# A change to a kernel

A Trainium2 kernel in raw Bass for eight cores. Each change is traced through the code before it is run; then its result is given, and at the end why.

## The inputs

From the reference program:

~~~python
kernel_name = 'mk_hybrid_d1_jaxref_r8_25d5ce'
~~~

The reference program's inputs, by name, type and shape, before any split over the cores:

~~~text
L0_attn_a_x: float32 [2, 1024, 128]
L0_attn_a_w_qkv: float32 [8, 16, 48]
L0_attn_a_w_proj: float32 [8, 16, 16]
L0_attn_a_b_proj: float32 [128]
L0_attn_b_ln1_g: float32 [128]
L0_attn_b_ln1_b: float32 [128]
L0_attn_b_w_qkv: float32 [128, 384]
L0_attn_b_b_qkv: float32 [384]
L0_attn_b_w_out: float32 [128, 128]
L0_attn_b_b_out: float32 [128]
L0_attn_b_ln2_g: float32 [128]
L0_attn_b_ln2_b: float32 [128]
L0_attn_b_w1: float32 [128, 512]
L0_attn_b_b1: float32 [512]
L0_attn_b_w2: float32 [512, 128]
L0_attn_b_b2: float32 [128]
L0_ffn_router_w: float32 [8, 128]
L0_ffn_w1: float32 [8, 512, 128]
L0_ffn_b1: float32 [8, 512]
L0_ffn_w2: float32 [8, 128, 512]
L0_ffn_b2: float32 [8, 128]
~~~

## The kernel

This version passes the check below. Parts that the changes do not touch are left out, as marked.

~~~python
from contextlib import ExitStack
import numpy as np
import concourse.bass as bass
from concourse import mybir
F32 = mybir.dt.float32
F32R = mybir.dt.float32r
BF16 = mybir.dt.bfloat16
ALU = mybir.AluOpType
ACT = mybir.ActivationFunctionType
AX = mybir.AxisListType.X
P = 128
B, N, CORES = 2, 1024, 8
OWN = B * N // CORES
BK = 64
TQ = OWN + BK
NT = N // P
H, D = 16, 8
SCALE = float(D) ** -0.5
EPS = 1e-5
PAIRS, QUADS = H // 2, H // 4
E, FF = 8, 512
LATE_EXPERTS = 2
FC = FF // P
WINDOWS = OWN // BK
K_PARTS = (0, 0, 0, 1, 1, 2)
Q_PARTS = (0, 1, 2, 0, 1, 0)
NR = len(K_PARTS)
PAIR_ROWS = 2 * D
STACK = NR * PAIR_ROWS
MAX_PARTS = 2
MAXROWS = slice(STACK, STACK + MAX_PARTS)
OWN_AT = BK
COLS0 = ((0, OWN_AT, P), (1, OWN_AT + P, P), (2, 0, BK))
COLS1 = ((0, 0, P), (1, P, P))
FIRST = dict(ident=P, wk0=STACK, wq0=2 * STACK)
SECOND = dict(wq=2 * P, wk=P, wv=P)
LATER = dict(wpa=P, bpa=P, rw=E, b1e=E * FC, colb=12, maskh=H, hm=2,
             wqkvb=3 * P, bvb=P, bob=P, b2b=P, wob=P, w1b=FF, w2b=FC * P)
HALVES = dict(identb=P, less=P, lessk=2 * STACK, lessq=2 * STACK, selk=3 * STACK, selq=3 * STACK, causal=P, tri=E * E)
SELECTS = dict(selk2=3 * STACK, selq2=3 * STACK, selk3=3 * STACK, selq3=3 * STACK)
LN1G, LN1B, LN2G, LN2B, BQ, BKC, B1C = 0, 1, 2, 3, 4, 5, 6
STEPS = NT
ON_CHIP = 4
THROUGH_DRAM = ((ON_CHIP, PAIRS),)
STACKS_IN = 16 * 6
MAX_AT = ((1, 4, 7, 11, 14), (2, 4, 8, 12, 14))
TURN_AT = (12, 11)
VALUES_AT = ((0, 5, 8, 12), (3, 6, 10, 11))
NORM_AT = 15
AHEAD_OF = ((1, 3), (1, 4), (2, 0), (2, 1), (2, 2))
FIRST_PAIR = {2: [("max", 1, 2)], 3: [("v", 0)], 4: [("max", 1, 3)], 6: [("max", 1, 4)], 8: [("v", 1)],
# ... lines 52 to 74 left out
AHEAD = [("max", 0, 0), ("max", 0, 1), ("all_k", 1), ("all_q",), ("less_k", 1, 0), ("less_k", 1, 1), ("max", 0, 2),
         ("less_q", 1), ("less_k", 2, 0), ("less_k", 2, 1), ("max", 0, 3), ("less_q", 2), ("max", 0, 4),
         ("stack",), ("turn", 0), ("max", 1, 0), ("max", 1, 1)]
MAIN = AHEAD + [x for p in range(PAIRS) for i in range(2 * STEPS) for x in extras(p, i)]
SLOTTED = [x for x in MAIN if x[0] in ("max", "turn", "norm", "kstack", "qstack")]
def slot_of(item):
    return SLOTTED.index(item) % 2
def max_number(p, c):
    return sum(x[0] == "max" for x in SLOTTED[:SLOTTED.index(("max", p, c)) + 1])
def offsets(sizes):
    at, found = 0, {}
    for name, n in sizes.items():
        found[name] = (at, at + n)
        at += n
    return found, at
def build(nc, dram, out):
    with ExitStack() as ctx:
        def sb(name, shape, dt=F32, stack=ctx):
            return stack.enter_context(nc.sbuf_tensor(name, shape, dt))
        sems = {}
        def S(name):
            if name not in sems:
                sems[name] = ctx.enter_context(nc.semaphore(name))
            return sems[name]
        def packed(name, sizes, dt):
            found, total = offsets(sizes)
            whole = sb(name, [P, total], dt)
            return whole, {k: whole[:, a:b] for k, (a, b) in found.items()}
# ... lines 103 to 110 left out
        wpa, bpa, rw, colb, maskh, hm = (c2[k] for k in ("wpa", "bpa", "rw", "colb", "maskh", "hm"))
# ... lines 112 to 117 left out
        SELK, SELQ = ({1: first_sel} | {p: c5[f"{name}{p}"].rearrange("p (s m) -> p s m", s=3) for p in range(2, ON_CHIP)}
# ... lines 119 to 122 left out
        X = sb("X", [P, NT, P])
        XN = sb("XN", [P, NT, P])
        HN = sb("HN", [P, 3, P])
# ... lines 126 to 136 left out
        XT = sb("XT", [P, N])
        WR = [sb(f"WR{j}", [P, 2, FF]) for j in range(2)]
        WH = sb("WH", [P, E, 2, FF], F32R)
        WL = sb("WL", [P, E, 2, FF], F32R)
        with ExitStack() as one:
            KA = sb("KA", [P, PAIRS, N], BF16, one)
            QZ = sb("QZ", [P, PAIRS, 2, TQ], BF16, one)
            QH = sb("QH", [P, PAIRS, 2, BK], BF16, one)
            Vs = sb("Vs", [P, NT, H, D + 1], F32, one)
            OT = sb("OT", [P, QUADS, TQ], F32, one)
# ... lines 147 to 153 left out
            EX = (even, odd)
            mx = sb("mx", [P, 2, 5], F32, one)
            mparts = sb("mparts", [P, 2, 5, MAX_PARTS], BF16, one)
        with ExitStack() as two:
            XH = sb("XH", [P, TQ], F32R, two)
            XL = sb("XL", [P, TQ], F32R, two)
            CB = sb("CB", [P, E, TQ], F32, two)
            L = sb("L", [P, 3, E], F32, two)
# ... lines 162 to 172 left out
            with ExitStack() as hidden:
                G = [sb(f"G{j}", [P, FC, TQ], F32, hidden) for j in range(2)]
                GH = [sb(f"GH{j}", [P, FC, TQ], F32R, hidden) for j in range(2)]
                GL = [sb(f"GL{j}", [P, FC, TQ], F32R, hidden) for j in range(2)]
            QF = sb("QF", [P, OWN], F32, two)
            QM = sb("QM", [P, WINDOWS, H, BK], F32, two)
            KT = sb("KT", [P, TQ], F32, two)
            Vb = sb("Vb", [P, WINDOWS, H, 32], F32, two)
            PB = [sb(f"PB{j}", [P, 4, P], F32, two) for j in range(4)]
            PT = [sb(f"PT{j}", [P, 4, P], F32, two) for j in range(4)]
# ... lines 183 to 185 left out
        ps = ctx.enter_context(nc.psum_tensor("ps", [P, 8, 512], F32))
        SB, OB, MB = (0, 1, 2), 3, (4, 6)
        LAST = (6, 5, 7)
        BACK = (0, 6, 3)
        UB, YB, CBB, TB = (0, 1, 2, 3), (4, 5, 6, 7), 6, 7
        REST = slice(ON_CHIP * PAIR_ROWS, P)
        kst = nc.dram_tensor("kst", (3, PAIR_ROWS, PAIRS - ON_CHIP, N), BF16, kind="Internal").ap()
        qst = nc.dram_tensor("qst", (3, PAIR_ROWS, PAIRS - ON_CHIP, 2 * TQ), BF16, kind="Internal").ap()
        block = ctx.enter_context(nc.Block())
        LATE_TURNS = 2 * WINDOWS - 2
        WITH_HALO, ALONE = ((0, P), (1, P), (2, BK)), ((0, P), (1, P))
        NORM_TILES = dict(na=tuple((t, P) for t in range(NT)), n0=WITH_HALO, nb=WITH_HALO,
# ... lines 198 to 202 left out
        def norm_moments(ve, tag, src, i):
            t, n = NORM_TILES[tag][i]
            nc.vector.bn_stats(st[0:n, t, :], src(t, n)).then_inc(S("norm_stats"), 1)
        def norm_aggregate(ve, tag, i):
            t, n = NORM_TILES[tag][i]
            ve.wait_ge(S("norm_stats"), norm_at[tag] + i + 1)
            nc.vector.bn_aggr(mv[0:n, t, :], st[0:n, t, :]).then_inc(S("norm_moments"), 1)
        def norm_apply(ve, tag, x, dst, i, rstd_count):
            t, n = NORM_TILES[tag][i]
            ve.wait_ge(S("norm_rstd"), rstd_count)
            nc.vector.tensor_scalar(dst[0:n, t, :], x[0:n, t, :], mv[0:n, t, 0:1], rstd[0:n, t:t + 1],
                                    ALU.subtract, ALU.mult).then_inc(S(f"{tag}_normed"), 1)
        def of_x(t, n):
            return X[0:n, t, :]
        SUMS = dict(n0=(2, 4, 1), nb=(0, 1, 2), nb2=(0, 1), n1=(4, 5))
        def sums(tag):
            return lambda t, n: ps[0:n, SUMS[tag][t], 0:P]
        def put_residual(tag, src, t, n):
            nc.tensor.matmul(sums(tag)(t, n), ident[0:n, 0:n], src[0:n, t, :], start=True, stop=False, skip_group_check=True)
        def copy_sums(act, tag, dst, done):
            for i, (t, n) in enumerate(NORM_TILES[tag]):
                act.wait_ge(S("norm_stats"), norm_at[tag] + i + 1)
                nc.scalar.activation(dst[0:n, t, :], sums(tag)(t, n), ACT.Copy).then_inc(S(done), 1)
        RSTD_AT = dict(na=0, n0=2, nb=3, nb2=5, n1=6)
        def norm_vector(ve, tag, x, dst, ready, copied):
            tiles = NORM_TILES[tag]
            for i in range(len(tiles)):
                ve.wait_ge(S(ready), i + 1)
                norm_moments(ve, tag, sums(tag), i)
            for i in range(len(tiles)):
                norm_aggregate(ve, tag, i)
            norm_guard(ve, 0, len(tiles), norm_at[tag] + len(tiles), rstd, 1.0, EPS)
            for i in range(len(tiles)):
                ve.wait_ge(S(copied), i + 1)
                norm_apply(ve, tag, x, dst, i, RSTD_AT[tag] + 1)
        def norm_guard(ve, lo, hi, moments, to, scale, eps):
            ve.wait_ge(S("norm_moments"), moments)
            nc.vector.tensor_scalar(to[:, lo:hi], mv[:, lo:hi, 1], scale, eps, ALU.mult, ALU.add).then_inc(S("norm_guarded"), 1)
        def norm_power(g, lo, hi, number, to):
            g.wait_ge(S("norm_guarded"), number)
            nc.gpsimd.tensor_tensor(to[:, lo:hi], to[:, lo:hi], mhalf[:, lo:hi], ALU.pow).then_inc(S("norm_rstd"), 1)
        def keep_warm(n, bank=5):
            for _ in range(n):
                nc.tensor.matmul(ps[:, bank, :], warmth[:, 0:P], warmth[:, :], start=True, stop=True)
        def turn(pe, src, cols, bank, normed):
            for i, (t, at, n) in enumerate(cols):
                pe.wait_ge(S(normed), i + 1)
                last = nc.tensor.transpose(ps[:, bank, at:at + n], src[0:n, t, :], ident[0:n, 0:n])
            return last
        ROUTE_APART = 10
        WEIGHED = {2: (), 3: (), 4: (0, 1), 5: (2, 3), 6: (4, 5), 7: ()}
        BIAS_AT = (1, 1)
        COMBINE_AT = (2, 0)
        def split_weights(ve, e, half):
            ve.wait_ge(S(f"w_in{e % 2}"), 16 * (e // 2 + 1))
            nc.vector.tensor_copy(WH[:, e, half, :], WR[e % 2][:, half, :]).then_inc(S("w_high_late"), 1)
            ve.wait_ge(S("w_high_late"), 2 * (e - E + LATE_EXPERTS) + half + 1)
            nc.vector.tensor_tensor(WL[:, e, half, :], WR[e % 2][:, half, :], WH[:, e, half, :], ALU.subtract)\
              .then_inc(S("w_low_late"), 1)
        class Mixture:
            def __init__(self, m, number, cols, residual, normed, warm):
                self.m, self.r, self.cols, self.residual, self.normed, self.warm = m, number, cols, residual, normed, warm
                self.n = sum(n for _, _, n in cols)
                self.e0 = E * number
            def sem(self, name):
                return S(f"{self.m}_{name}")
            def first_highs(self, e):
                return (E - 1) * self.r + max(e, 1)
            def tensor(self, pe):
                n, e0 = self.n, self.e0
                def up(e):
                    for f in range(FC):
                        w = slice(f * P, (f + 1) * P)
                        if e:
                            pe.wait_ge(S("gelu_out"), FC * (e0 + e - 1) + f + 1)
                        for k, (a, x) in enumerate(((WH, XH), (WL, XH), (WH, XL))):
                            if e == 0 and f == 0 and k == 2:
                                pe.wait_ge(self.sem("xl"), 1)
                            ins = nc.tensor.matmul(ps[:, UB[f], 0:n], a[:, e, 0, w], x[:, 0:n],
                                                   start=(k == 0), stop=(k == 2))
                        ins.then_inc(S("up_done"), 1)
                        if (e, f) == COMBINE_AT:
                            pe.wait_ge(self.sem("weights"), 1)
                            for t, at, k in self.cols:
                                last = nc.tensor.transpose(ps[0:E, TB, at:at + k], comb[0:k, t, :], ident[0:k, 0:k])
                            last.then_inc(self.sem("combT_full"), 1)
                def down(e):
                    if e >= len(YB):
                        pe.wait_ge(S("y_weighed"), e0 + e - len(YB) + 1)
                    if YB[e % len(YB)] == CBB:
                        pe.wait_ge(self.sem("acc0"), 1)
                    y = ps[:, YB[e % len(YB)], 0:n]
                    def product(f, a, g, k):
                        return nc.tensor.matmul(y, a[:, e, 1, f * P:(f + 1) * P], g[e % 2][:, f, 0:n],
                                                start=(f == 0 and k == 0), stop=(f == FC - 1 and k == 2))
                    for half in range(2):
# ... lines 299 to 302 left out
                        if half:
                            pe.wait_ge(S("g_high_second"), e0 + e + 1)
                        elif e == 1:
                            pe.wait_ge(self.sem("g_high_one"), 1)
# ... lines 307 to 309 left out
                        for f in chunks:
                            product(f, WH, GH, 0)
                            product(f, WL, GH, 1)
                        pe.wait_ge(S("g_low"), 2 * (e0 + e) + half + 1)
                        for f in chunks:
                            ins = product(f, WH, GL, 2)
                    ins.then_inc(S("down_done"), 1)
                pe.wait_ge(S(self.residual), len(self.cols))
                for t, at, k in self.cols:
                    last = nc.tensor.transpose(ps[:, YB[0], at:at + k], X[0:k, t, :], ident[0:k, 0:k])
                last.then_inc(S("residual_turned"), 1)
                keep_warm(*self.warm)
                for i, (t, at, k) in enumerate(self.cols):
                    pe.wait_ge(S(self.normed), i + 1)
                    for bank in (CBB, TB):
                        last = nc.tensor.transpose(ps[:, bank, at:at + k], XN[0:k, t, :], ident[0:k, 0:k])
                last.then_inc(self.sem("turned"), 1)
                keep_warm(2)
                pe.wait_ge(self.sem("xt"), 1)
                for t, at, k in self.cols:
                    last = nc.tensor.matmul(ps[0:k, CBB, t * E:(t + 1) * E], XT[:, at:at + k], rw, start=True, stop=True)
                last.then_inc(self.sem("logits"), 1)
                pe.wait_ge(S("w_low"), 4)
                pe.wait_ge(self.sem("xh"), 1)
                up(0)
                for e in range(1, E + 1):
                    if e < E:
                        if self.r == 0 and e < E - LATE_EXPERTS:
                            pe.wait_ge(S("w_low"), 4 * e + 4)
                        elif self.r == 0:
                            pe.wait_ge(S("w_low_late"), 2 * (e - E + LATE_EXPERTS) + 2)
                        up(e)
                    down(e - 1)
                pe.wait_ge(S("gelu_out"), FC * (e0 + E))
                pe.wait_ge(self.sem("acc"), E - 1)
                for t, at, k in self.cols:
                    nc.tensor.matmul(sums("nb")(t, k), acc[:, at:at + k], ident, start=True, stop=False, skip_group_check=True)
                pe.wait_ge(S("y_weighed"), e0 + E)
                for t, at, k in self.cols:
                    nc.tensor.matmul(sums("nb")(t, k), yw[(E - 1) % 2][:, at:at + k], ident, start=False, stop=True,
                                     skip_group_check=True).then_inc(self.sem("y_turned"), 1)
            def scalar(self, act):
# ... lines 352 to 354 left out
                act.wait_ge(self.sem("turned"), 1)
                nc.scalar.activation(XH[:, 0:n], ps[:, TB, 0:n], ACT.Copy).then_inc(self.sem("xh"), 1)
                def gelu(e, f):
                    act.wait_ge(S("up_done"), FC * (e0 + e) + f + 1)
                    if e >= 2 and f == 0:
                        act.wait_ge(S("g_low"), 2 * (e0 + e) - 2)
                    nc.scalar.activation(G[e % 2][:, f, 0:n], ps[:, UB[f], 0:n], ACT.Gelu,
                                         bias=b1e[:, e, f:f + 1]).then_inc(S("gelu_out"), 1)
                def high(e, half):
                    f = 2 * half
                    act.wait_ge(S("gelu_out"), FC * (e0 + e) + f + 2)
                    if e >= 2 or self.r:
                        act.wait_ge(S("down_done"), e0 + e - 1)
                    nc.scalar.activation(GH[e % 2][:, f:f + 2, 0:n], G[e % 2][:, f:f + 2, 0:n], ACT.Copy)\
                      .then_inc(S("g_high_second") if half else self.sem("g_high_one"), 1)
# ... lines 370 to 378 left out
            def vector(self, ve):
                n, e0 = self.n, self.e0
                ve.wait_ge(self.sem("turned"), 1)
                nc.vector.tensor_copy(XT[:, 0:n], ps[:, CBB, 0:n]).then_inc(self.sem("xt"), 1)
                ve.wait_ge(self.sem("xt"), 1)
                ve.wait_ge(self.sem("xh"), 1)
                nc.vector.tensor_tensor(XL[:, 0:n], XT[:, 0:n], XH[:, 0:n], ALU.subtract).then_inc(self.sem("xl"), 1)
                def high(e):
                    if e >= 2:
                        ve.wait_ge(S("down_done"), e0 + e - 1)
                    ve.wait_ge(S("gelu_out"), FC * (e0 + e) + 2)
                    nc.vector.tensor_copy(GH[e % 2][:, 0:2, 0:n], G[e % 2][:, 0:2, 0:n]).then_inc(S("g_high_first"), 1)
                def low(e, half):
                    f = slice(2 * half, 2 * half + 2)
                    if e >= 2:
                        ve.wait_ge(S("down_done"), e0 + e - 1)
                    if half:
                        ve.wait_ge(S("g_high_second"), e0 + e + 1)
                    elif e == 1:
                        ve.wait_ge(self.sem("g_high_one"), 1)
                    else:
                        ve.wait_ge(S("g_high_first"), self.first_highs(e))
                    nc.vector.tensor_tensor(GL[e % 2][:, f, 0:n], G[e % 2][:, f, 0:n], GH[e % 2][:, f, 0:n], ALU.subtract)\
                      .then_inc(S("g_low"), 1)
                def weigh(e):
                    ve.wait_ge(S("down_done"), e0 + e + 1)
                    ve.wait_ge(self.sem("cb_in"), 16)
                    if e >= 2:
                        ve.wait_ge(self.sem("acc"), e - 1)
                    nc.vector.tensor_tensor(yw[e % 2][:, 0:n], ps[:, YB[e % len(YB)], 0:n], CB[:, e, 0:n], ALU.mult)\
                      .then_inc(S("y_weighed"), 1)
                self.route(ve, (lambda: high(0), lambda: low(0, 0)), lambda: low(0, 1))
                low(1, 0)
                low(1, 1)
                for e in range(2, E):
                    high(e)
                    low(e, 0)
                    if e == E - 1:
                        weigh(E - 2)
                    low(e, 1)
                    if e == 2:
                        ve.wait_ge(self.sem("bias_full"), 1)
                        ve.wait_ge(self.sem("xh"), 1)
                        nc.vector.tensor_tensor(acc[:, 0:n], acc[:, 0:n], ps[:, CBB, 0:n], ALU.add).then_inc(self.sem("acc0"), 1)
                    if self.r == 0 and e in (2, 3):
                        split_weights(ve, E - 1, e - 2)
# ... lines 425 to 427 left out
            def route(self, ve, first_half, second_half):
                done = self.sem("route")
                count = [0]
                def step(ins):
                    count[0] += 1
                    ins.then_inc(done, 1)
                    return count[0]
                nt = len(self.cols)
                ve.wait_ge(S("l_clear"), 1)
                ve.wait_ge(self.sem("logits"), 1)
                for t, _, k in self.cols:
                    ins = nc.vector.tensor_copy(L[0:k, t, :], ps[0:k, CBB, t * E:(t + 1) * E])
                filled = step(ins)
                l, tie, beat = L[:, 0:nt, :], ties[:, 0:nt], beats[:, 0:nt]
                mine = l.unsqueeze(3).broadcast_to([P, nt, E, E])
                theirs = l.unsqueeze(2).broadcast_to([P, nt, E, E])
                ve.wait_ge(done, filled)
                tied = step(nc.vector.tensor_tensor(tie, theirs, mine, ALU.is_equal))
                highest = step(nc.vector.tensor_reduce(lmax[:, 0:nt], l, AX, ALU.max))
                beaten = step(nc.vector.tensor_tensor(beat, theirs, mine, ALU.is_gt))
                ve.wait_ge(done, tied)
                lower = step(nc.vector.tensor_tensor(tie, tie, tri.unsqueeze(1).broadcast_to([P, nt, E, E]), ALU.mult))
                ve.wait_ge(done, highest)
                step(nc.vector.tensor_tensor(cres[:, 0:nt, :], l,
                                             lmax[:, 0:nt].unsqueeze(2).broadcast_to([P, nt, E]), ALU.subtract))
                ve.wait_ge(done, lower)
                beaten = step(nc.vector.tensor_tensor(beat, beat, tie, ALU.add))
                first_half[0]()
                ve.wait_ge(done, beaten)
                ranked = step(nc.vector.tensor_reduce(rank[:, 0:nt, :], beat, AX, ALU.add))
                first_half[1]()
                r, c = rank[:, 0:nt, :], comb[:, 0:nt, :]
                ve.wait_ge(done, ranked)
                chosen = step(nc.vector.scalar_tensor_tensor(c, r, 1.0, cres[:, 0:nt, :], ALU.is_equal, ALU.mult))
                ve.wait_ge(done, chosen)
                apart_at = step(nc.vector.tensor_reduce(apart[:, 0:nt], c, AX, ALU.add))
                assert apart_at == ROUTE_APART
                second_half()
                ratio = ratios[:, 0:nt]
                ve.wait_ge(self.sem("exps"), 1)
                total = step(nc.vector.tensor_scalar(lmax[:, 0:nt], ratio, 1.0, None, ALU.add))
                second = step(nc.vector.scalar_tensor_tensor(c, r, 1.0, ratio.unsqueeze(2).broadcast_to([P, nt, E]),
                                                             ALU.is_equal, ALU.mult))
                ve.wait_ge(done, total)
                inverse = step(nc.vector.reciprocal(lmax[:, 0:nt], lmax[:, 0:nt]))
                ve.wait_ge(done, second)
                both = step(nc.vector.scalar_tensor_tensor(c, r, 0.0, c, ALU.is_equal, ALU.add))
                ve.wait_ge(done, inverse)
                ve.wait_ge(done, both)
                nc.vector.tensor_tensor(c, c, lmax[:, 0:nt].unsqueeze(2).broadcast_to([P, nt, E]), ALU.mult)\
                  .then_inc(self.sem("weights"), 1)
            def sync(self, sp):
                combs = nc.dram_tensor(f"{self.m}_combs", (E, self.n), F32, kind="Internal").ap()
                sp.wait_ge(self.sem("combT"), 1)
                sp.dma_start(combs, combT[:, 0:self.n]).then_inc(self.sem("combs_out"), 16)
                sp.wait_ge(self.sem("combs_out"), 16)
                sp.dma_start(CB[:, :, 0:self.n], combs.unsqueeze(0).broadcast_to([P, E, self.n])).then_inc(self.sem("cb_in"), 16)
            def gpsimd(self, g):
                n, nt = self.n, len(self.cols)
                g.wait_ge(self.sem("route"), ROUTE_APART)
                nc.gpsimd.tensor_tensor(ratios[:, 0:nt], euler[:, 0:nt], apart[:, 0:nt], ALU.pow)\
                  .then_inc(self.sem("exps"), 1)
                g.wait_ge(self.sem("acc0"), 1)
                for e in range(E - 1):
                    g.wait_ge(S("y_weighed"), self.e0 + e + 1)
                    if e:
                        g.wait_ge(self.sem("acc"), e)
                    nc.gpsimd.tensor_tensor(acc[:, 0:n], acc[:, 0:n], yw[e % 2][:, 0:n], ALU.add).then_inc(self.sem("acc"), 1)
        mix0 = Mixture("m0", 0, COLS0, "x1", "n0_normed", (3, 5))
        mix1 = Mixture("m1", 1, COLS1, "x3", "n1_normed", (4, 6))
        @block.sync
        def _(sp):
            for i in range(2):
                sp.dma_start(X[:, 4 * i:4 * i + 4, :], dram["x"].rearrange("(t p) c -> p t c", p=P)[:, 4 * i:4 * i + 4, :])\
                  .then_inc(S(f"x_in{i}"), 16)
            sp.dma_start(first[:, :], dram["first"]).then_inc(S("first_in"), 16)
            sp.dma_start(second[:, :], dram["second"]).then_inc(S("second_in"), 16)
            sp.dma_start(halves[:, :], dram["halves"]).then_inc(S("halves_in"), 16)
            sp.dma_start(selects[:, :], dram["selects"]).then_inc(S("selects_in"), 16)
            sp.dma_start(KA[MAXROWS, :, :].rearrange("r a t -> r (a t)"), dram["ones"]).then_inc(S("ones_in"), 16)
            for part in range(3):
                for i in range(2):
                    sp.wait_ge(S(f"k_copied{i}"), part + 1)
                sp.dma_start(kst[part].rearrange("q a t -> a q t"), partk[REST, part, :]).then_inc(S("kst_out"), 16)
                sp.wait_ge(S("q_copied"), part + 1)
                sp.dma_start(qst[part].rearrange("q a n -> a q n"), partq[REST, part, :, :].rearrange("p j t -> p (j t)"))\
                  .then_inc(S("qst_out"), 16)
            sp.wait_ge(S("kst_out"), 3 * 16)
            sp.wait_ge(S("qst_out"), 3 * 16)
            for a, b in THROUGH_DRAM:
                row = 0
                for part, groups in ((0, 3), (1, 2), (2, 1)):
                    rows = PAIR_ROWS * groups
                    sp.dma_start(KA[row:row + rows, a:b, :].rearrange("r a t -> r (a t)"),
                                 kst[part, :, a - ON_CHIP:b - ON_CHIP, :].rearrange("q a t -> q (a t)").unsqueeze(0)
                                 .broadcast_to([groups, PAIR_ROWS, (b - a) * N])).then_inc(S(f"stacks_in{a}"), 16)
                    row += rows
                row = 0
                for parts in (3, 2, 1):
# ... lines 527 to 530 left out
                    row += rows
            sp.wait_ge(S("stacks_in4"), STACKS_IN)
            sp.dma_start(later[:, :], dram["later"]).then_inc(S("later_in"), 16)
            sp.dma_start(b2[:, :], dram["b2"]).then_inc(S("small_in"), 16)
            for e in range(E):
                if e >= 2:
                    sp.wait_ge(S("w_low"), 4 * (e - 1))
                sp.dma_start(WR[e % 2][:, :, :], dram["ffn_w"][e]).then_inc(S(f"w_in{e % 2}"), 16)
            mix0.sync(sp)
            mix1.sync(sp)
            for t in range(2):
                sp.wait_ge(S("m1_x"), t + 1)
                sp.dma_start(out[t * P:(t + 1) * P, :], X[:, t, :]).then_inc(S("stored"), 16)
            sp.wait_ge(S("stored"), 2 * 16)
        @block.gpsimd
        def _(g):
# ... lines 547 to 552 left out
            def split_weights(e):
                g.wait_ge(S(f"w_in{e % 2}"), 16 * (e // 2 + 1))
                for i in range(4):
                    c = (slice(None), i // 2, slice(256 * (i % 2), 256 * (i % 2) + 256))
                    wh, wl, raw = WH[:, e][c], WL[:, e][c], WR[e % 2][c]
                    nc.gpsimd.tensor_copy(wh, raw).then_inc(S("w_high"), 1)
                    g.wait_ge(S("w_high"), 4 * e + i + 1)
                    nc.gpsimd.tensor_tensor(wl, raw, wh, ALU.subtract).then_inc(S("w_low"), 1)
# ... lines 561 to 578 left out
            for w, h in ((1, slice(8, H)), (2, slice(0, H)), (3, slice(0, H))):
                nh = h.stop - h.start
                nc.gpsimd.tensor_tensor(QM[:, w, h, :], QF[:, w * BK:(w + 1) * BK].unsqueeze(1).broadcast_to([P, nh, BK]),
                                        maskh[:, h].unsqueeze(2).broadcast_to([P, nh, BK]), ALU.mult).then_inc(S("qm_late"), 1)
            g.wait_ge(S("hbv_set"), 1)
            g.wait_ge(S("vb_scaled"), 2)
            for w0, w1, bias in ((0, 1, hbv), (1, WINDOWS, bvb)):
                v = Vb[:, w0:w1, :, 0:D]
                nc.gpsimd.tensor_tensor(v, v, bias.rearrange("p (h d) -> p h d", h=H).unsqueeze(1)
                                        .broadcast_to([P, w1 - w0, H, D]), ALU.add).then_inc(S("vb_out"), 1)
            g.wait_ge(S("m0_x"), 2)
            g.wait_ge(S("norm_rstd"), RSTD_AT["nb"] + 2)
# ... lines 591 to 605 left out
        def _(act):
# ... lines 607 to 610 left out
            act.wait_ge(S("na_turned"), 1)
            nc.scalar.activation(XT[:, 0:512], ps[:, 0, :], ACT.Copy).then_inc(S("xt_first"), 1)
            for stage in range(3):
                for i in range(2):
# ... lines 615 to 618 left out
            def k_part(stage, i, ready):
                act.wait_ge(S("k_ready"), ready)
                nc.scalar.activation(partk[:, stage, 512 * i:512 * i + 512], ps[:, i, :], ACT.Copy).then_inc(S(f"k_copied{i}"), 1)
            def q_part(stage):
                act.wait_ge(S("q_ready"), stage + 1)
                nc.scalar.activation(partq[:, stage, :, :], ps[:, 2:4, 0:TQ], ACT.Copy).then_inc(S("q_copied"), 1)
# ... lines 625 to 635 left out
            def stack_out(p):
                bank = MB[slot_of(("kstack", p))]
                act.wait_ge(S("k_stacked"), p)
                nc.scalar.activation(KA[0:STACK, p, :], ps[0:STACK, bank:bank + 2, :].rearrange("p a n -> p (a n)"), ACT.Copy)\
                  .then_inc(S("ka_out"), 1)
            def v_out(i):
                act.wait_ge(S("vs_set"), 1)
                act.wait_ge(S("a_v"), i + 1)
                nc.scalar.activation(Vs[:, 4 * i:4 * i + 4, :, 0:D].rearrange("p m h d -> p (m h) d"),
                                     ps[:, OB, :].rearrange("p (m d) -> p m d", d=D), ACT.Copy).then_inc(S("v_out"), 1)
            def turned(p):
                bank = MB[slot_of(("turn", p))]
                act.wait_ge(S("turned"), p + 1)
                nc.scalar.activation(QZ[MAXROWS, p, :, OWN_AT:TQ],
                                     ps[MAXROWS, bank, :].rearrange("p (j n) -> p j n", j=2), ACT.Copy)
                nc.scalar.activation(QZ[MAXROWS, p, :, 0:BK],
                                     ps[MAXROWS, bank + 1, 0:P].rearrange("p (j n) -> p j n", j=2), ACT.Copy)\
                  .then_inc(S("turn_out"), 1)
            def values_out(q):
                act.wait_ge(S("pv_done"), STEPS * (q + 1))
                nc.scalar.activation(OT[:, q, :], ps[:, OB, 0:TQ], ACT.Copy).then_inc(S("o_out"), 1)
# ... lines 657 to 682 left out
            for t, at, n in COLS0:
                act.wait_ge(S("o_back"), t + 1)
                nc.scalar.activation(XT[:, at:at + n], ps[:, BACK[t], 0:n], ACT.Copy).then_inc(S("o_xt"), 1)
            nc.scalar.activation(warm[:, :], mhalf[:, 0:1], ACT.Gelu)
            copy_sums(act, "n0", X, "x1")
# ... lines 688 to 701 left out
            def b_exp(u):
                act.wait_ge(S("b_shifted"), u + 1)
                nc.scalar.activation(PB[u % 4][:, :, :], PB[u % 4][:, :, :], ACT.Exp).then_inc(S("b_exp"), 1)
            def b_pt(u):
                act.wait_ge(S("b_pturned"), u + 1)
                if u >= 4:
                    act.wait_ge(S("b_pv"), u - 3)
                nc.scalar.activation(PT[u % 4][:, :, :], ps[:, 4 + u % 2, :].rearrange("p (a n) -> p a n", a=4),
                                     ACT.Copy).then_inc(S("b_pt"), 1)
            def b_xt(t):
                act.wait_ge(S("ob_back"), t + 1)
                nc.scalar.activation(XT[:, t * P:(t + 1) * P], ps[:, 2 + t, 0:P], ACT.Copy).then_inc(S("ob_xt"), 1)
            def b_out(u):
                act.wait_ge(S("b_pv"), u + 1)
                w, i = u // 2, u % 2
                at = BK * (w % 2)
                nc.scalar.activation(OTb[:, w // 2, 2 * i:2 * i + 2, at:at + BK],
                                     ps[:, 6 + i, 0:2 * BK].rearrange("p (q n) -> p q n", q=2),
                                     ACT.Copy).then_inc(S("ob_out"), 1)
# ... lines 721 to 753 left out
        def _(ve):
# ... lines 755 to 768 left out
            ve.wait_ge(S("na_turned"), 2)
            nc.vector.tensor_copy(XT[:, 512:1024], ps[:, 1, :]).then_inc(S("xt_second"), 1)
            for stage in range(3):
                for j in range(2):
# ... lines 773 to 775 left out
            def gather_halo(a, b):
                nc.vector.tensor_copy(QH[0:STACK, a:b, :, :], QZ[0:STACK, a:b, :, 0:BK]).then_inc(S("qh_out"), 1)
# ... lines 778 to 781 left out
            def split_max(p):
                m, parts, done = mx[:, p % 2, :], mparts[:, p % 2], S("max_split")
                ve.wait_ge(S("max_done"), max_number(p, 4))
                if p >= 2:
                    ve.wait_ge(S("turned"), p - 1)
                nc.vector.tensor_copy(parts[:, :, 0], m).then_inc(done, 1)
                ve.wait_ge(done, MAX_PARTS * p + 1)
                nc.vector.tensor_tensor(parts[:, :, 1], m, parts[:, :, 0], ALU.subtract).then_inc(done, 1)
            def head_norm(q, bank):
# ... lines 791 to 795 left out
                for i, (t0, t1, n) in enumerate(((0, 2, P), (2, 3, BK))):
# ... lines 797 to 799 left out
                    nc.vector.tensor_tensor(
                        HN[0:n, t0:t1, 32 * q:32 * q + 32].rearrange("p t (h d) -> p t h d", h=4), o[:, :, :, 0:D],
                        r.unsqueeze(3).broadcast_to([n, t1 - t0, 4, D]), ALU.mult).then_inc(S("o_normed"), 1)
            seen = 0
            for item in SLOTTED:
# ... lines 805 to 837 left out
            for t, _, n in COLS0:
                ve.wait_ge(S("rs_ready"), 2 * QUADS - 1 + t)
                nc.vector.tensor_tensor(
                    HN[0:n, t, P - 32:P].rearrange("p (h d) -> p h d", h=4),
                    ps[0:n, LAST[t], 0:P].rearrange("p (h c) -> p h c", h=4)[:, :, 0:D],
                    rs[0:n, t, 4 * QUADS - 4:4 * QUADS].unsqueeze(2).broadcast_to([n, 4, D]), ALU.mult).then_inc(S("o_normed"), 1)
            norm_vector(ve, "n0", X, XN, "a_projected", "x1")
            mix0.vector(ve)
# ... lines 846 to 858 left out
            def spread(w, i):
                h = slice(8 * i, 8 * i + 8)
                q = ps[:, 3, w * BK:(w + 1) * BK].unsqueeze(1).broadcast_to([P, 8, BK])
                nc.vector.scalar_tensor_tensor(QM[:, w, h, :], q, colb[:, BQ:BQ + 1], maskh[:, h].unsqueeze(2).broadcast_to([P, 8, BK]),
                                               ALU.add, ALU.mult).then_inc(S("qm_early"), 1)
            def scores_of(u):
                return ps[:, u % 4, :].rearrange("p (a n) -> p a n", n=P)
            def b_max(u):
                ve.wait_ge(S("b_scored"), u + 1)
                nc.vector.tensor_reduce(mxb[:, u % 4, :], scores_of(u), AX, ALU.max).then_inc(S("b_max"), 1)
            def b_shift(u):
                ve.wait_ge(S("b_max"), u + 1)
                if u >= 4:
                    ve.wait_ge(S("b_pturned"), u - 3)
                nc.vector.tensor_tensor(PB[u % 4][:, :, :], scores_of(u),
                                        mxb[:, u % 4, :].unsqueeze(2).broadcast_to([P, 4, P]),
                                        ALU.subtract).then_inc(S("b_shifted"), 1)
# ... lines 876 to 878 left out
            def b_norm(t):
                ve.wait_ge(S("ob_turned"), t + 1)
                o = ps[:, t, :].rearrange("p (h c) -> p h c", h=H)
                nc.vector.reciprocal(rs[:, t, :], o[:, :, D]).then_inc(S("b_inverse"), 1)
                ve.wait_ge(S("b_inverse"), t + 1)
                nc.vector.tensor_tensor(HN[:, t, :].rearrange("p (h d) -> p h d", h=H), o[:, :, 0:D],
                                        rs[:, t, :].unsqueeze(2).broadcast_to([P, H, D]), ALU.mult).then_inc(S("ob_normed"), 1)
            def b_pt(u):
                ve.wait_ge(S("b_pturned"), u + 1)
                ve.wait_ge(S("b_pv"), u - 3)
                nc.vector.tensor_copy(PT[u % 4][:, :, :], ps[:, 4 + u % 2, :].rearrange("p (a n) -> p a n", a=4))\
                  .then_inc(S("b_pt_late"), 1)
# ... lines 891 to 900 left out
        def _(pe):
# ... lines 902 to 915 left out
            def first_of_k(i):
                pe.wait_ge(S(("xt_first", "xt_second")[i]), 1)
                nc.tensor.matmul(ps[0:STACK, 2 + i, :], wk0, XT[:, 512 * i:512 * i + 512], start=True, stop=True)\
                  .then_inc(S("k0_ready"), 1)
            def first_of_q(j):
                pe.wait_ge(S("wq0_scaled"), 1)
                nc.tensor.matmul(ps[0:STACK, 4 + j, 0:TQ], wq0[:, j, :], XT[:, 0:TQ], start=True, stop=True).then_inc(S("q0_ready"), 1)
            def less_k0(stage, i):
                pe.wait_ge(S("k0_copied"), 2 * (stage - 1) + i + 1)
                nc.tensor.matmul(ps[0:STACK, 2 + i, :], lessk[0:STACK, stage - 1, :],
                                 first_k[0:STACK, stage - 1, 512 * i:512 * i + 512],
                                 start=False, stop=True, skip_group_check=True).then_inc(S("k0_ready"), 1)
            def less_q0(stage, j):
                pe.wait_ge(S("q0_copied"), 2 * (stage - 1) + j + 1)
                nc.tensor.matmul(ps[0:STACK, 4 + j, 0:TQ], lessq[0:STACK, stage - 1, :], first_q[0:STACK, stage - 1, j, :],
                                 start=False, stop=True, skip_group_check=True).then_inc(S("q0_ready"), 1)
# ... lines 932 to 944 left out
            def do_all_k(i):
                nc.tensor.matmul(ps[:, i, :], wk, XT[:, 512 * i:512 * i + 512], start=True, stop=True).then_inc(S("k_ready"), 1)
            def do_all_q():
                pe.wait_ge(S("wq_scaled"), 1)
                pe.wait_ge(S("k0_copied"), 6)
                for j in range(2):
                    last = nc.tensor.matmul(ps[:, 2 + j, 0:TQ], wq[:, j * P:(j + 1) * P], XT[:, 0:TQ], start=True, stop=True)
                last.then_inc(S("q_ready"), 1)
            def do_less_k(stage, i):
                pe.wait_ge(S(f"k_copied{i}"), stage)
                nc.tensor.matmul(ps[:, i, :], less, partk[:, stage - 1, 512 * i:512 * i + 512],
                                 start=False, stop=True, skip_group_check=True).then_inc(S("k_ready"), 1)
            def do_less_q(stage):
                pe.wait_ge(S("q_copied"), stage)
                for j in range(2):
                    last = nc.tensor.matmul(ps[:, 2 + j, 0:TQ], less, partq[:, stage - 1, j, :],
                                            start=False, stop=True, skip_group_check=True)
                last.then_inc(S("q_ready"), 1)
# ... lines 963 to 975 left out
            def do_v(i):
                if i:
                    pe.wait_ge(S("v_out"), 1)
                for t in range(4):
                    m = 4 * i + t
                    last = nc.tensor.matmul(ps[:, OB, t * P:(t + 1) * P], XT[:, m * P:(m + 1) * P], wv, start=True, stop=True)
                last.then_inc(S("a_v"), 1)
# ... lines 983 to 1020 left out
            def do_turn(p):
                bank = MB[slot_of(("turn", p))]
                slot_free(("turn", p))
                pe.wait_ge(S("max_split"), MAX_PARTS * (p + 1))
                for c in range(5):
                    o = ps[MAXROWS, bank, c * P:(c + 1) * P] if c < 4 else ps[MAXROWS, bank + 1, 0:P]
                    last = nc.tensor.matmul(o, mparts[:, p % 2, c, :], identb, start=True, stop=True)
                last.then_inc(S("turned"), 1)
            def do_norm(q):
                bank = MB[slot_of(("norm", q))]
                slot_free(("norm", q))
                pe.wait_ge(S("o_out"), q + 1)
                for t, at, n in COLS0:
                    last = nc.tensor.transpose(ps[0:n, bank, t * P:(t + 1) * P], OT[:, q, at:at + n], ident)
                last.then_inc(S("o_turned"), 1)
            def do_pv(q, k):
                pe.wait_ge(S("exp_done"), 2 * STEPS * (2 * q + 1) + 2 * k + 2)
                if q == 0 and k == 0:
                    pe.wait_ge(S("v_out"), 2)
                if k == 0 and q:
                    pe.wait_ge(S("o_out"), q)
                for h in range(4):
                    last = nc.tensor.matmul(ps[32 * h:32 * h + D + 1, OB, 0:TQ], Vs[:, k, 4 * q + h, :],
                                            EX[h // 2][:, k, h % 2, :], start=(k == 0), stop=(k == STEPS - 1))
                last.then_inc(S("pv_done"), 1)
            def do_kstack(p):
                bank = MB[slot_of(("kstack", p))]
                slot_free(("kstack", p))
                pe.wait_ge(S("selects_in"), 16)
                for i in range(2):
                    for s in range(3):
                        last = nc.tensor.matmul(ps[0:STACK, bank + i, :], SELK[p][:, s, :], partk[:, s, 512 * i:512 * i + 512],
                                                start=(s == 0), stop=(s == 2))
                last.then_inc(S("k_stacked"), 1)
            def do_qstack(p):
                bank = MB[slot_of(("qstack", p))]
                slot_free(("qstack", p))
                pe.wait_ge(S("selects_in"), 16)
                for j in range(2):
                    for s in range(3):
                        last = nc.tensor.matmul(ps[0:STACK, bank + j, 0:TQ], SELQ[p][:, s, :], partq[:, s, j, :],
                                                start=(s == 0), stop=(s == 2))
                last.then_inc(S("q_stacked"), 1)
            DO = dict(kstack=do_kstack, qstack=do_qstack, max=do_max, turn=do_turn, norm=do_norm, pv=do_pv, less_k=do_less_k, less_q=do_less_q,
# ... lines 1065 to 1105 left out
            pe.wait_ge(S("b_xt"), 1)
            nc.tensor.matmul(ps[:, 1, 0:P], wqkvb[:, P:2 * P], XT[:, 0:P], start=True, stop=True).then_inc(S("b_k"), 1)
            nc.tensor.matmul(ps[:, 3, 0:OWN], wqkvb[:, 0:P], XT[:, BK:TQ], start=True, stop=True).then_inc(S("b_q"), 1)
            nc.tensor.matmul(ps[:, 4, P:TQ], wqkvb[:, P:2 * P], XT[:, P:TQ], start=True, stop=True).then_inc(S("b_k"), 1)
            nc.tensor.matmul(ps[:, 5, 0:OWN], wqkvb[:, 0:P], XT[:, BK:TQ], start=True, stop=True).then_inc(S("b_q"), 1)
            def b_all_values():
                for w in range(WINDOWS):
                    last = nc.tensor.matmul(ps[:, 6, w * P:(w + 1) * P], XT[:, w * BK:w * BK + P], wqkvb[:, 2 * P:3 * P],
                                            start=True, stop=True)
                last.then_inc(S("b_v"), 1)
# ... lines 1116 to 1132 left out
            def b_turn(u):
                pe.wait_ge(S("b_exp"), u + 1)
                if u >= 2:
                    pe.wait_ge(S("b_pt"), u - 1)
                for a in range(4):
                    last = nc.tensor.transpose(ps[:, 4 + u % 2, a * P:(a + 1) * P], PB[u % 4][:, a, :], ident)
                last.then_inc(S("b_pturned"), 1)
# ... lines 1140 to 1154 left out
            def b_heads(t):
                pe.wait_ge(S("b_shifted"), 5 + t)
                for q in range(QUADS):
                    if q % 2 == 0:
                        pe.wait_ge(S("ob_out"), 4 * t + 3 + q // 2)
                    last = nc.tensor.transpose(ps[:, t, q * P:(q + 1) * P], OTb[:, t, q, :], ident)
                last.then_inc(S("ob_turned"), 1)
            def b_back(t):
                pe.wait_ge(S("ob_normed"), t + 1)
                nc.tensor.transpose(ps[:, 2 + t, 0:P], HN[:, t, :], ident).then_inc(S("ob_back"), 1)
                if t == 0:
                    pe.wait_ge(S("xn_biased"), 1)
                put_residual("nb2", XN, t, P)
            def b_project(t):
                pe.wait_ge(S("ob_xt"), t + 1)
                nc.tensor.matmul(sums("nb2")(t, P), XT[:, t * P:(t + 1) * P], wob, start=False, stop=True, skip_group_check=True)\
                  .then_inc(S("b_projected"), 1)
# ... lines 1172 to 1193 left out
            for f in range(FC):
                nc.tensor.matmul(ps[:, f, 0:OWN], w1b[:, f * P:(f + 1) * P], XT[:, 0:OWN], start=True, stop=True).then_inc(S("mlp_up"), 1)
            pe.wait_ge(S("x_plus"), 1)
            for t, n in ALONE:
                put_residual("n1", X, t, n)
            for f in range(FC):
                pe.wait_ge(S("mlp_gelu"), f + 1)
                for t in range(2):
                    ins = nc.tensor.matmul(sums("n1")(t, P), Gb[:, f, t * P:(t + 1) * P], w2b[:, f, :],
                                           start=False, stop=(f == FC - 1), skip_group_check=True)
                    if f == FC - 1:
                        ins.then_inc(S("mlp_down"), 1)
            keep_warm(3, 6)
            mix1.tensor(pe)
def kernel(**inputs):
# ... lines 1209 to 1213 left out
    def blockdiag(w):
        g, ci, co = w.shape
        full = np.zeros((g * ci, g * co), f32)
        for k in range(g):
            full[k * ci:(k + 1) * ci, k * co:(k + 1) * co] = w[k]
        return full
    def rows(v):
        return np.broadcast_to(v, (P, v.shape[0]))
    def selector(parts, pair=1):
        full = np.zeros((P, 3, STACK), f32)
        for r, part in enumerate(parts):
            for i in range(PAIR_ROWS):
                full[PAIR_ROWS * pair + i, part, PAIR_ROWS * r + i] = 1
        return full.reshape(P, -1)
    def taking_off(parts):
        full = np.zeros((P, 2, STACK), f32)
        for r, part in enumerate(parts):
            for i in range(PAIR_ROWS * r, PAIR_ROWS * (r + 1)):
                full[i, :part, i] = -1
        return full.reshape(P, -1)
# ... lines 1234 to 1244 left out
    cols = [a["L0_attn_b_ln1_g"], a["L0_attn_b_ln1_b"], a["L0_attn_b_ln2_g"], a["L0_attn_b_ln2_b"],
            bq[0:P], bq[P:2 * P]] + [a["L0_attn_b_b1"][f * P:(f + 1) * P] for f in range(FC)]
    cols += [np.zeros(P, f32)] * (12 - len(cols))
    def pack(sizes, parts, dt):
        for name, n in sizes.items():
            assert parts[name].shape == (P, n), (name, parts[name].shape)
        return np.ascontiguousarray(np.concatenate([parts[k] for k in sizes], axis=1).astype(dt) if dt is bf16
                                    else np.concatenate([parts[k] for k in sizes], axis=1))
# ... lines 1253 to 1259 left out
    shared = {
        "first": pack(FIRST, dict(ident=np.eye(P, dtype=f32), wk0=np.tile(wqkv[:, P:P + PAIR_ROWS], (1, NR)),
                                  wq0=np.tile(wq[:, :, 0].reshape(P, 2, PAIR_ROWS), (1, 1, NR)).reshape(P, 2 * STACK)), f32),
# ... lines 1263 to 1288 left out
    dram = {k[3:]: nc.dram_tensor(k, v.shape, mybir.dt.from_np(v.dtype), kind="ExternalInput").ap()
            for k, v in in_maps[0].items()}
    out = nc.dram_tensor("out", (OWN, P), F32, kind="ExternalOutput").ap()
# ... lines 1292 to 1295 left out
~~~

## The check

Each version is built for the chip and then run in the instruction-level simulator with its race detector on. The run must end, and the outputs must be finite and agree with the reference within bounds. A version can fail by a data race, a semaphore race, a deadlock, NaN or inf, wrong values, a read of memory that it has not written, or a refusal by the build. The simulator fills memory that was never written with NaN and refuses most reads of bytes that still belong to an earlier tile. The race detector takes semaphore waits and drains, with what follows from them, as order. Queue order serves between TensorE's matmuls and transposes, except in the row-tile case below; on another engine it does not order a compute instruction's write after an earlier compute instruction's read, whatever the distance. It also counts as data races, when nothing orders them, two engines on one PSUM bank and 32-partition quadrant, reads included; two matmuls from different row tiles of one tiling mode into one bank and quadrant; and two Pool instructions in which different Q7 cores both read or both write the same 16 partitions, the cores being counted from each operand's start partition. A wait on an engine's compute instruction covers its earlier compute instructions. Most reads of SBUF or PSUM bytes last written under another tensor's name are refused, padding included.

## Change 1, to the kernel above

~~~diff
--- before.py
+++ after.py
@@ -252,7 +252,7 @@
         ROUTE_APART = 10
         WEIGHED = {2: (), 3: (), 4: (0, 1), 5: (2, 3), 6: (4, 5), 7: ()}
         BIAS_AT = (1, 1)
-        COMBINE_AT = (2, 0)
+        COMBINE_AT = (2, 3)
         def split_weights(ve, e, half):
             ve.wait_ge(S(f"w_in{e % 2}"), 16 * (e // 2 + 1))
             nc.vector.tensor_copy(WH[:, e, half, :], WR[e % 2][:, half, :]).then_inc(S("w_high_late"), 1)
@@ -270,16 +270,29 @@
                 return (E - 1) * self.r + max(e, 1)
             def tensor(self, pe):
                 n, e0 = self.n, self.e0
+                def up_product(e, f, k):
+                    a, x = ((WH, XH), (WL, XH), (WH, XL))[k]
+                    return nc.tensor.matmul(ps[:, UB[f], 0:n], a[:, e, 0, f * P:(f + 1) * P], x[:, 0:n],
+                                            start=(k == 0), stop=(k == 2))
+                def first_up():
+                    for f in range(2):
+                        up_product(0, f, 0)
+                        up_product(0, f, 1)
+                    pe.wait_ge(self.sem("xl"), 1)
+                    for f in range(2):
+                        up_product(0, f, 2).then_inc(S("up_done"), 1)
+                    for t, at, k in self.cols:
+                        last = nc.tensor.matmul(ps[0:k, CBB, t * E:(t + 1) * E], XT[:, at:at + k], rw, start=True, stop=True)
+                    last.then_inc(self.sem("logits"), 1)
+                    for f in range(2, FC):
+                        for k in range(3):
+                            ins = up_product(0, f, k)
+                        ins.then_inc(S("up_done"), 1)
                 def up(e):
                     for f in range(FC):
-                        w = slice(f * P, (f + 1) * P)
-                        if e:
-                            pe.wait_ge(S("gelu_out"), FC * (e0 + e - 1) + f + 1)
-                        for k, (a, x) in enumerate(((WH, XH), (WL, XH), (WH, XL))):
-                            if e == 0 and f == 0 and k == 2:
-                                pe.wait_ge(self.sem("xl"), 1)
-                            ins = nc.tensor.matmul(ps[:, UB[f], 0:n], a[:, e, 0, w], x[:, 0:n],
-                                                   start=(k == 0), stop=(k == 2))
+                        pe.wait_ge(S("gelu_out"), FC * (e0 + e - 1) + f + 1)
+                        for k in range(3):
+                            ins = up_product(e, f, k)
                         ins.then_inc(S("up_done"), 1)
                         if (e, f) == COMBINE_AT:
                             pe.wait_ge(self.sem("weights"), 1)
@@ -325,13 +338,10 @@
                         last = nc.tensor.transpose(ps[:, bank, at:at + k], XN[0:k, t, :], ident[0:k, 0:k])
                 last.then_inc(self.sem("turned"), 1)
                 keep_warm(2)
-                pe.wait_ge(self.sem("xt"), 1)
-                for t, at, k in self.cols:
-                    last = nc.tensor.matmul(ps[0:k, CBB, t * E:(t + 1) * E], XT[:, at:at + k], rw, start=True, stop=True)
-                last.then_inc(self.sem("logits"), 1)
                 pe.wait_ge(S("w_low"), 4)
                 pe.wait_ge(self.sem("xh"), 1)
-                up(0)
+                pe.wait_ge(self.sem("xt"), 1)
+                first_up()
                 for e in range(1, E + 1):
                     if e < E:
                         if self.r == 0 and e < E - LATE_EXPERTS:
@@ -402,7 +412,7 @@
                       .then_inc(S("g_low"), 1)
                 def weigh(e):
                     ve.wait_ge(S("down_done"), e0 + e + 1)
-                    ve.wait_ge(self.sem("cb_in"), 16)
+                    ve.wait_ge(self.sem("cb_in"), 16 * (1 + e // (E // 2)))
                     if e >= 2:
                         ve.wait_ge(self.sem("acc"), e - 1)
                     nc.vector.tensor_tensor(yw[e % 2][:, 0:n], ps[:, YB[e % len(YB)], 0:n], CB[:, e, 0:n], ALU.mult)\
@@ -444,6 +454,7 @@
                 ve.wait_ge(done, filled)
                 tied = step(nc.vector.tensor_tensor(tie, theirs, mine, ALU.is_equal))
                 highest = step(nc.vector.tensor_reduce(lmax[:, 0:nt], l, AX, ALU.max))
+                first_half[0]()
                 beaten = step(nc.vector.tensor_tensor(beat, theirs, mine, ALU.is_gt))
                 ve.wait_ge(done, tied)
                 lower = step(nc.vector.tensor_tensor(tie, tie, tri.unsqueeze(1).broadcast_to([P, nt, E, E]), ALU.mult))
@@ -452,17 +463,16 @@
                                              lmax[:, 0:nt].unsqueeze(2).broadcast_to([P, nt, E]), ALU.subtract))
                 ve.wait_ge(done, lower)
                 beaten = step(nc.vector.tensor_tensor(beat, beat, tie, ALU.add))
-                first_half[0]()
+                first_half[1]()
                 ve.wait_ge(done, beaten)
                 ranked = step(nc.vector.tensor_reduce(rank[:, 0:nt, :], beat, AX, ALU.add))
-                first_half[1]()
+                second_half()
                 r, c = rank[:, 0:nt, :], comb[:, 0:nt, :]
                 ve.wait_ge(done, ranked)
                 chosen = step(nc.vector.scalar_tensor_tensor(c, r, 1.0, cres[:, 0:nt, :], ALU.is_equal, ALU.mult))
                 ve.wait_ge(done, chosen)
                 apart_at = step(nc.vector.tensor_reduce(apart[:, 0:nt], c, AX, ALU.add))
                 assert apart_at == ROUTE_APART
-                second_half()
                 ratio = ratios[:, 0:nt]
                 ve.wait_ge(self.sem("exps"), 1)
                 total = step(nc.vector.tensor_scalar(lmax[:, 0:nt], ratio, 1.0, None, ALU.add))
@@ -481,7 +491,8 @@
                 sp.wait_ge(self.sem("combT"), 1)
                 sp.dma_start(combs, combT[:, 0:self.n]).then_inc(self.sem("combs_out"), 16)
                 sp.wait_ge(self.sem("combs_out"), 16)
-                sp.dma_start(CB[:, :, 0:self.n], combs.unsqueeze(0).broadcast_to([P, E, self.n])).then_inc(self.sem("cb_in"), 16)
+                for some in (slice(0, E // 2), slice(E // 2, E)):
+                    sp.dma_start(CB[:, some, 0:self.n], combs[some].unsqueeze(0).broadcast_to([P, E // 2, self.n]))                      .then_inc(self.sem("cb_in"), 16)
             def gpsimd(self, g):
                 n, nt = self.n, len(self.cols)
                 g.wait_ge(self.sem("route"), ROUTE_APART)
~~~

### Trace

**Step 1. Hunks in order.**
- `COMBINE_AT` (2, 0) → (2, 3): moves the comb transposes into bank TB=7, `weights`, `combT_full`.
- `up_product`, `first_up`, `up`: expert 0 gets its own routine. Banks 0-3 are UB, logits go to CBB=6, and the semaphores are `xl`, `up_done`, `logits`, `gelu_out`.
- Call site: the logits block moves into `first_up`; the `xt` wait moves after `w_low` and `xh`.
- `weigh`: the `cb_in` threshold becomes `16 * (1 + e // 4)`.
- `route`: `high(0)`, `low(0,0)`, `low(0,1)` are each issued earlier.
- `sync`: one CB load becomes two loads of four experts, both on `cb_in`.

**Step 2. Comb transposes at (2, 3).** Could PE and Vector wait on each other?
- PE reaches `pe.wait_ge(self.sem("weights"), 1)` after all of up(2). By then up(0), up(1), down(0) and up(2) have been issued.
- Vector's route needs logits and expert 0's gelus, plus `exps` from Pool. PE has issued all of the inputs to these earlier.
- In up(2), f=3 waits for `gelu_out` ≥ 4(e0+1)+4, that is expert 1's last gelu. The printed `gelu` for expert 1 waits only on `up_done`.
- Bank 7 next belongs to `YB[3]`, written by down(3), which follows up(4).
- The scalar copy of combT is in left-out lines, so its place in that queue cannot be checked. No cycle appears in the printed lines.

**Step 3. `first_up` counts.**
- Trip f=0: k=0 and k=1 into bank 0. Trip f=1: the same into bank 1.
- After `xl`, k=2 goes to banks 0 and 1 and `up_done` rises by 2. Logits follow, then f=2 and f=3 add 2 more, 4 in total.
- `gelu` waits for `FC * (e0 + e) + f + 1`, so 1, 2, 3, 4 for r=0 and 33 to 36 for r=1. The order f=0,1,2,3 is kept.
- Two accumulation groups are open together, but in banks 0 and 1. A `first_mm` clears only its own 2 KiB bank, so neither start clears the other.
- `up` now always waits on `FC * (e0 + e - 1) + f + 1`. It is called with e from 1 to 7 only, so the dropped `if e` changes nothing.

**Step 4. Logits later: bank 6 and the waits.**
- Vector's read of bank 6 into XT increments `xt`, and PE waits `xt` before `first_up`. This orders that read before the logits write.
- `xh` is also waited, so Scalar's read of bank 7 is over.
- The operands XT and `rw` are the same as before. XT is complete under `xt`.

Can the `w_low` wait, now ahead of logits, close a cycle through Pool?
- Pool's `g.wait_ge(self.sem("route"), ROUTE_APART)` needs route step 10. In the earlier order step 10 already followed `high(0)`, which needs `gelu_out`, which needs expert 0's up, which needs `w_low` ≥ 4.
- So expert 0's split already had to precede that Pool wait. The new order asks no more of it.

`xl` is computed by Vector before `route` and needs only `xt` and `xh`, so PE's `xl` wait ahead of logits is met.

**Step 5. Route order.**
- `high(0)` is now after step 3 and waits for `gelu_out` ≥ 4·e0+2. Those gelus come from f=0 and f=1, issued before logits.
- `low(0,0)` after step 7 waits on `g_high_first` ≥ `first_highs(0)`: 1 for r=0 and 8 for r=1. Mixture 0 contributes e=0 and e=2..7, which is 7, then mixture 1's `high(0)` makes 8. This agrees.
- `low(0,1)` after step 8 waits on `g_high_second` ≥ e0+1. Scalar's `high(0,1)` needs gelu 4, from f=3, which needs nothing from route.
- Steps: filled 1, tied 2, highest 3, beaten 4, lower 5, cres 6, beaten 7, ranked 8, chosen 9, apart 10. The assertion holds.
- The waits on `done` name the same instructions as before. The moved calls touch G, GH and GL only, not the route's buffers.

**Step 6. The split CB load.** The lines are:
`for some in (slice(0, E // 2), slice(E // 2, E)):` with `sp.dma_start(CB[:, some, 0:self.n], ...)` and `.then_inc(self.sem("cb_in"), 16)`.

Shapes: CB[:, 0:4, 0:n] against a broadcast [128, 4, n], then CB[:, 4:8, 0:n]. Both sources lie in `combs`, complete under `combs_out` ≥ 16. They are legal HWDGE loads with no cast.

The thresholds in `weigh` are:
- e=0: 16·(1+0) = 16.
- e=3: 16·(1+0) = 16.
- e=4: 16·(1+1) = 32.
- e=7: 32.

At 32 both loads have landed. Does 16 mean that the first one has?
- SP issues the second load without any wait on `cb_in` between. Both are in flight on the one semaphore.
- The Trainium skill's DMA page states that each participating engine posts its own +1, that completion is not FIFO per issuing engine, and that with two DMAs sharing a semaphore a wait for the first's total can pass on the second's early completions. It prescribes one semaphore per in-flight slot.
- With 128 partitions, k=16 for each. Fifteen engines may finish load 0 and one of those may also finish its share of load 1: 15 + 1 = 16 while the sixteenth engine's partitions of CB[:, 0:4] are stale.
- Both being on SP's queue does not help: each engine keeps ring order on its own ring, but nothing orders the 16 engines together.

Then `weigh(0)` reads `CB[:, 0, 0:n]`. Its other wait is `down_done` ≥ e0+1, which says nothing about the load. Is there another wait that covers it? `weigh(1)`, `weigh(2)` and `weigh(3)` use the same 16, and nothing printed in `weigh` or `sync` separates the increments.

**Step 7. Do other shared DMA semaphores use partial totals?**
- `stored` waits for 32 of 32, `kst_out` for 48 of 48, `stacks_in4` for its total.
- `w_in{e % 2}` does use partial totals, but load e is issued only after `w_low` ≥ 4(e−1). Expert e−2's split waited on the previous load, so only one load per semaphore is in flight.
- `cb_in` is therefore the one printed case of a partial threshold with two loads in flight.

**Step 8. Weighing.** PE, Vector route and bank use close on the printed waits. The wait `cb_in` ≥ 16 can be met by increments of either load on every schedule, since no edge orders the second load's increments after that wait. That is an ambiguous wait, and the unordered read of CB follows from it. The forecast is a semaphore race on `cb_in`, with a data race on CB as the second possible name.

Verdict before the run: it fails with a semaphore race (chance of passing: 6 in 100).

### Result

The version failed with a semaphore race.

~~~text
SemaphoreRace: DVE (I-1339) waits for semaphore $120 m0_cb_in >= 16, which can be met by SP (I-102) (incremented it to 16) and also by SP (I-103) (incremented it to 32): on hardware the wait may pass after either.
~~~

## Trying a fix

Step 6 found it: I-102 and I-103 are SP's two CB loads, unordered on $120 `m0_cb_in`, and DVE I-1339 waits for 16. The halves need separate counts. `combs_out`, already waited to 16 before either load, can count the second without a new semaphore or serialising them.

~~~diff
--- before.py
+++ after.py
@@ -413,5 +413,8 @@
                 def weigh(e):
                     ve.wait_ge(S("down_done"), e0 + e + 1)
-                    ve.wait_ge(self.sem("cb_in"), 16 * (1 + e // (E // 2)))
+                    if e < E // 2:
+                        ve.wait_ge(self.sem("cb_in"), 16)
+                    else:
+                        ve.wait_ge(self.sem("combs_out"), 2 * 16)
                     if e >= 2:
                         ve.wait_ge(self.sem("acc"), e - 1)
@@ -492,6 +495,7 @@
                 sp.dma_start(combs, combT[:, 0:self.n]).then_inc(self.sem("combs_out"), 16)
                 sp.wait_ge(self.sem("combs_out"), 16)
-                for some in (slice(0, E // 2), slice(E // 2, E)):
-                    sp.dma_start(CB[:, some, 0:self.n], combs[some].unsqueeze(0).broadcast_to([P, E // 2, self.n]))                      .then_inc(self.sem("cb_in"), 16)
+                for some, landed in ((slice(0, E // 2), "cb_in"), (slice(E // 2, E), "combs_out")):
+                    sp.dma_start(CB[:, some, 0:self.n], combs[some].unsqueeze(0).broadcast_to([P, E // 2, self.n]))\
+                      .then_inc(self.sem(landed), 16)
             def gpsimd(self, g):
                 n, nt = self.n, len(self.cols)
~~~

`cb_in` now receives only the first load's 16. On `combs_out`, the second load is issued after SP's wait for the store's 16, so its increments cannot meet that wait, and 32 means that store and load have both landed. Both mixtures take the same code under their own names. No semaphore is added. The remaining risk is a fault hidden behind this one in the reordered route or in the left-out combT copy, which appears small. Chance of passing: 90 in 100.

The patched version passed the check.

The pass confirms that the ambiguous wait is gone; on a chip the patched version was not run. The patch cures the fault: 16 on `cb_in` and 32 on `combs_out` are each the full total of the DMAs that increment that semaphore. Both halves of CB can still be in flight together, so nothing of the change is given up.

## Why change 1 failed

The rule that decides is the one that step 6 takes from the Trainium skill's DMA page: while two DMAs are in flight on one semaphore, a partial total does not tell which of them has landed. Before the change one load incremented `cb_in`, so 16 was its full total.

A chip could be harmed too: that page reports stale partitions on trn2 from this pattern. This kernel on a chip is not run.

The trace in hindsight. The forecast was right, and step 6 decided it.

Recounts agree: route step 10 for `apart_at`, `first_highs(0)` of 1 and 8, the `up_done` thresholds of `gelu` from 33 to 36 for expert 0 of mixture 1, and one load in flight per `w_in` semaphore.

Step 2 left combT's copy open because it is in left-out lines, and step 7's total for `stacks_in4` partly rests on left-out loads. The patched version keeps the moved logits, route and comb transposes, so the pass settles those doubts for the simulator only. The data race on CB that step 8 named second has the same origin, and giving each half a separate full count removes it.

To carry over. When one DMA is split into several on the same semaphore, check every wait below the new total: unless the later load's increments are ordered after that wait or after the earlier load's increments, a partial threshold does not prove which load landed. A wait for one load alone, with the other in flight, then needs a semaphore that the other does not increment; a wait for the full total of both may keep the shared one.
